# A change to a kernel

A Trainium2 kernel in raw Bass. Each change is traced through the code before it is run; then its result is given, and at the end why.

## The inputs

From the reference program:

~~~python
kernel_name = 'mk_decoder_postln_d1_seqx_r8_3b9038'
~~~

The reference program's inputs, by name, type and shape:

~~~text
x: float32 [4, 256, 256]
itok_BxS_13_99985: int32 [4, 256]
ctx_2048: float32 [4, 256, 256]
L0_attn_Wq: float32 [64, 256]
L0_attn_Wk: float32 [64, 256]
L0_attn_Wv: float32 [256, 256]
L0_attn_Wo: float32 [256, 256]
L0_ffn_Wr: float32 [256, 4]
L0_ffn_br: float32 [4]
L0_ffn_Wg: float32 [4, 256, 1024]
L0_ffn_Wu: float32 [4, 256, 1024]
L0_ffn_Wd: float32 [4, 1024, 256]
~~~

## The kernel

This version passes the check below. Parts that the changes do not touch are left out, as marked.

~~~python
from contextlib import ExitStack
import math
import numpy as np
import concourse.bass as bass
from concourse import mybir
ALU = mybir.AluOpType
ACT = mybir.ActivationFunctionType
AX = mybir.AxisListType
F32 = mybir.dt.float32
F32R = mybir.dt.float32r
BF16 = mybir.dt.bfloat16
I32 = mybir.dt.int32
P = 128
# ... lines 14 to 16 left out
TOKENS = BATCH * SEQ
CHUNKS = TOKENS // P
RANK = 64
E = 4
# ... lines 21 to 25 left out
MOST = (TOKENS + E * (P - 1)) // P
T = MOST - 1
# ... lines 28 to 34 left out
REGION = TOKENS
BLOCKS2 = E * (REGION // P) + 1
PIECE = 512
GU = DK * 2 * FQ
CHUNK = GU + (FQ // P) * D
SLOTS = 3
CW = E + D + E
# ... lines 42 to 50 stand in the diff
ADDED_BY_PE = (T - 2, T - 1)
PAD_PARTS = [(0, 3), (3, 5), (5, 7), (7, REGION // P)]
GROUP_OF = {t: n for n, (a, b) in enumerate(GROUPS) for t in range(a, b)}
GROUP_ENDING = {b - 1: n for n, (a, b) in enumerate(GROUPS)}
def route_kernel(nc, aw, xT_in, x_in, ids_in, wr_in, br_in, ctx_in, ctxn_in, wffn_in, out):
    scr1 = nc.dram_tensor("x1_sorted", (T * P, ROW), F32).ap()
    scr2 = nc.dram_tensor("x2_sorted", (BLOCKS2 * P, ROW), F32).ap()
    with ExitStack() as ctx:
        def sb(name, shape, dt=F32):
            return ctx.enter_context(nc.sbuf_tensor(name, shape, dt))
        def sem(name):
            return ctx.enter_context(nc.semaphore(name))
# ... lines 63 to 72 left out
        ones_f = sb("ones_f", [P, P])
# ... lines 74 to 91 left out
        ends = sb("ends", [P, E, CHUNKS])
# ... lines 93 to 106 left out
        m1cum = sb("m1cum", [P, CHUNKS + 1, E], BF16)
        pos1 = sb("pos1", [P, CHUNKS, E])
        key1 = sb("key1", [P, CHUNKS])
# ... lines 110 to 116 stand in the diff
        nth = sb("nth", [P, BLOCKS])
        begins_half = sb("begins_half", [P, E, CHUNKS])
        by_size = sb("by_size", [P, 2, BLOCKS])
        nth_by_size = sb("nth_by_size", [P, 2 * BLOCKS])
        block_wrap = sb("block_wrap", [P, MOST])
        joint_expert = sb("joint_expert", [P, 2], I32)
# ... lines 123 to 128 stand in the diff
        past = sb("past", [P, MOST, E - 1])
        expert = sb("expert", [P, MOST])
        off1 = sb("off1", [P, MOST], I32)
        off2 = sb("off2", [P, MOST], I32)
        row2 = sb("row2", [P, MOST], I32)
# ... lines 134 to 181 left out
        bank = [ctx.enter_context(nc.psum_tensor(f"bank{i}", [P, 512], F32)) for i in range(8)]
        pQK, pZ, pT, pR1, pW = bank[0], bank[1], bank[4], bank[6], bank[7]
        def pS(b, i):
# ... lines 185 to 191 stand in the diff
        fX = [bank[0], bank[7]]
        fA, fH, fY = [bank[1], bank[5]], [bank[2], bank[6]], [bank[3], bank[4]]
        d_aqk, d_avo, d_xT0, d_xT, d_x, d_ids, d_wr = (
            sem(n) for n in ("d_aqk", "d_avo", "d_xT0", "d_xT", "d_x", "d_ids", "d_wr"))
# ... lines 196 to 202 stand in the diff
        pad_ready = sem("pad_ready")
        ones_ready = sem("ones_ready")
        pads_step, pads_ready = sem("pads_step"), sem("pads_ready")
        wvo_done, wvo_copied = sem("wvo_done"), sem("wvo_copied")
        m1_ready, r1_done, route1 = sem("m1_ready"), sem("r1_done"), sem("route1")
        qk_done, z_done, s_done, t_done, o_done = (sem(n) for n in ("qk_done", "z_done", "s_done", "t_done", "o_done"))
        qk_copied, z_copied, exp_done, aT_copied = (sem(n) for n in ("qk_copied", "z_copied", "exp_done", "aT_copied"))
        negmax_ready, o_read = sem("negmax_ready"), sem("o_read")
        var_ready, rstd_ready, row_ready = sem("var_ready"), sem("rstd_ready"), sem("row_ready")
        split_hi, split_lo, split_lo_dve = sem("split_hi"), sem("split_lo"), sem("split_lo_dve")
        dve_step = sem("dve_step")
        x_done, xhi_done, xlo_done, g_done = (sem(n) for n in ("x_done", "xhi_done", "xlo_done", "g_done"))
        silu_done, h_done, ht_done, hhi_done, hlo_done = (
            sem(n) for n in ("silu_done", "h_done", "ht_done", "hhi_done", "hlo_done"))
        y_done, y_read = sem("y_done"), sem("y_read")
        d_ctxn = sem("d_ctxn")
        br_done, wrc_ready, m_done, router = (
            sem(n) for n in ("br_done", "wrc_ready", "m_done", "router"))
        mT_done, mT_copied = sem("mT_done"), sem("mT_copied")
        aggr_ready, x1_copied, h1_copied = sem("aggr_ready"), sem("x1_copied"), sem("h1_copied")
        ve2_ready, rstd2_ready = sem("ve2_ready"), sem("rstd2_ready")
        tok_moved = sem("tok_moved")
        y_evicted = sem("y_evicted")
        nmr2_ready = sem("nmr2_ready")
        x2_ready, nmr_ready = sem("x2_ready"), sem("nmr_ready")
        logit_ready, mask_ready, r_done, slot_ready = (
            sem(n) for n in ("logit_ready", "mask_ready", "r_done", "slot_ready"))
        tables, row_table = sem("tables"), sem("row_table")
        lshift_ready, lexp_done = sem("lshift_ready"), sem("lexp_done")
        out_ready = sem("out_ready")
# ... lines 233 to 257 left out
        def piece_list(n):
# ... lines 259 to 261 left out
                o = ((q % 2) * E + e) * CHUNK + i * PIECE
                got.append((staged(n, i), w_hi[:, o:o + PIECE], w_lo[:, o:o + PIECE]))
# ... lines 264 to 270 stand in the diff
            if q == NQ - 1:
# ... lines 272 to 278 stand in the diff
        block = ctx.enter_context(nc.Block())
        @block.sync
        def _(sp):
            xT_rows = xT_in.rearrange("p (k n) -> p k n", k=DK)
            def load_chunk(n):
                if n > BESIDE:
                    wait_los_of(sp, n - SLOTS if n > BESIDE + SLOTS else n - SLOTS - 1)
                sp.dma_start(stage[:, slot(n), :], wffn_in[n]).then_inc(d_chunk[slot(n)], 16)
            def load_beside():
                for i in range(PIECES):
                    sp.dma_start(beside[i], wffn_in[BESIDE][:, i * PIECE:(i + 1) * PIECE]).then_inc(d_beside, 16)
            sp.dma_start(awt[:, 0:QKW], aw[:, 0:QKW]).then_inc(d_aqk, 16)
            sp.dma_start(xT[:, :, 0:SEQ], xT_rows[:, :, 0:SEQ]).then_inc(d_xT0, 16)
            sp.dma_start(awt[:, QKW:], aw[:, QKW:]).then_inc(d_avo, 16)
            sp.dma_start(xT[:, :, SEQ:], xT_rows[:, :, SEQ:]).then_inc(d_xT, 16)
            load_chunk(0)
            sp.dma_start(buf[:, 0:CHUNKS, 0:D], x_in.rearrange("p (c d) -> p c d", c=CHUNKS)).then_inc(d_x, 16)
            sp.wait_ge(pad_ready, 1)
# ... lines 297 to 299 left out
            sp.dma_start(ctxn, ctxn_in.rearrange("p (e k f) -> p e k f", e=E, k=DK)).then_inc(d_ctxn, 16)
            load_chunk(2)
            sp.dma_start(ctx4[:, :, :, E:E + D], ctx_in.rearrange("p (e k d) -> p e k d", e=E, k=DK)).then_inc(d_ctx, 16)
# ... lines 303 to 309 left out
            sp.wait_ge(pads_ready, 1)
            load_pads(0)
            def sorted_rows(t):
                sp.dma_start(rows[:, t, :], scr1[t * P:(t + 1) * P, :]).then_inc(d_rows[t], 16)
            sp.wait_ge(d_scat1[0], 16 * 2 * SORTED)
            for t in range(EARLY):
                sorted_rows(t)
            sp.wait_ge(d_scat1[1], 16 * (CHUNKS - 2 * SORTED))
            sp.wait_ge(tables, 1)
            for t in range(EARLY, T):
                sorted_rows(t)
            sp.wait_ge(d_ctx, 16)
            sp.wait_ge(router, 2)
            joint1 = sp.value_load(off1[0:1, JOINT + 1:MOST], min_val=0, max_val=(E - 1) * DK * CW)
            sp.dma_start(ctx_joint, ctx_f[:, bass.ds(joint1, DK * CW)]).then_inc(d_joint, 16)
            for i in range(1, len(PAD_PARTS)):
                load_pads(i)
            sp.dma_start(scr2[E * REGION:BLOCKS2 * P, :], padrow[:]).then_inc(d_init2[-1], 16)
            for n in range(E, E + SLOTS):
                load_chunk(n)
            def first_row(t):
                return sp.value_load(row2[0:1, t:t + 1], min_val=0, max_val=(BLOCKS2 - 1) * P)
# ... lines 332 to 358 stand in the diff
            for n in range(E + SLOTS, NQ * E):
                if n in (2 * E + SLOTS, 3 * E + SLOTS):
# ... lines 361 to 363 left out
            sp.wait_ge(d_out, 16 * T)
        @block.gpsimd
        def _(pool):
            def const(ins):
                ins.then_inc(consts, 1)
                const.n += 1
            const.n = 0
# ... lines 371 to 383 left out
            const(g.memset(buf[:, :, LOG:ROW], 0.0))
            const(g.iota(tile_no[:], pattern=[[1, MOST]], base=0, channel_multiplier=0,
                         allow_small_or_imprecise_dtypes=True))
            const(g.iota(tile_no1[:], pattern=[[1, MOST]], base=1, channel_multiplier=0,
                         allow_small_or_imprecise_dtypes=True))
            const(g.iota(begins[:], pattern=[[REGION, E], [P, CHUNKS]], base=0, channel_multiplier=0,
                         allow_small_or_imprecise_dtypes=True))
            const(g.iota(begins_half[:], pattern=[[REGION, E], [P, CHUNKS]], base=SMALL, channel_multiplier=0,
                         allow_small_or_imprecise_dtypes=True))
            const(g.iota(ends[:], pattern=[[REGION, E], [P, CHUNKS]], base=P, channel_multiplier=0,
                         allow_small_or_imprecise_dtypes=True))
            const(g.iota(expert_of[:].rearrange("p (e c) -> p e c", e=E), pattern=[[1, E], [0, CHUNKS]], base=0,
# ... lines 396 to 403 stand in the diff
            g.memset(padrow[:, TOK:TOK + 1], FAR).then_inc(pad_ready, 1)
            const(g.memset(cap[:, :, 0:1], LOW))
            const(g.memset(tile_no1[:, T:MOST], T + 0.5))
            const(g.affine_select(out=ident[:], in_=ident[:], compare_op=ALU.is_equal, fill=0.0, base=0,
                                  pattern=[[-1, P]], channel_multiplier=1))
            const(g.affine_select(out=below[:], in_=below[:], compare_op=ALU.is_gt, fill=0.0, base=0,
                                  pattern=[[1, P]], channel_multiplier=-1))
            const(g.iota(buf[:, 0:CHUNKS, TOK], pattern=[[P, CHUNKS]], base=0, channel_multiplier=1,
                         allow_small_or_imprecise_dtypes=True))
            assert const.n == CONSTS
# ... lines 414 to 416 left out
            def split(k):
                _, _, src, hi, lo = all_pieces[k]
                pool.wait_ge(split_hi, k + 1)
                g.tensor_tensor(out=lo, in0=src, in1=hi.bitcast(F32), op=ALU.subtract).then_inc(split_lo, 1)
# ... lines 421 to 424 left out
            def scatter1(c):
                pool.wait_ge(row_ready, c + 1)
                g.indirect_dma_start(out=scr1, out_offset=bass.IndirectOffsetOnAxis(ap=slot1[:, c:c + 1], axis=0),
                                     in_=buf[:, c, :], in_offset=None, bounds_check=T * P - 1,
                                     oob_is_err=False).then_inc(d_scat1[c // (2 * SORTED)], 16)
# ... lines 430 to 440 left out
            def move_tokens():
                for t in range(T):
                    pool.wait_ge(d_rows[t], 16)
                g.tensor_scalar(out=choice[:, :, E + 1], in0=rows[:, :, TOK], scalar1=FAR / 2, scalar2=VALID_SCALE,
                                op0=ALU.subtract, op1=ALU.mult).then_inc(tok_moved, 1)
                g.tensor_copy(buf[:, :, TOK], rows[:, :, TOK]).then_inc(tok_moved, 1)
                pool.wait_ge(tok_moved, 2)
            def root2(n):
                a, b = GROUPS[n]
# ... lines 450 to 452 left out
            def scatter2(t):
                pool.wait_ge(slot_ready, GROUP_OF[t] + 1)
# ... lines 455 to 461 stand in the diff
            scatter2(0)
            root2(1)
# ... lines 464 to 469 left out
            pool.wait_ge(d_init2[2], 16)
            scatter2(5)
# ... lines 472 to 478 stand in the diff
                    pool.wait_ge(lshift_ready, 1)
                    g.tensor_tensor(out=lexp[:], in0=base_e[:], in1=lshift[:], op=ALU.pow).then_inc(lexp_done, 1)
                for k in pieces_beside(j):
                    split(k)
            root(LN3, 0, 0)
            for n, t in enumerate(last_order):
# ... lines 485 to 487 left out
                g.indirect_dma_start(out=out, out_offset=bass.IndirectOffsetOnAxis(ap=outidx[:, t:t + 1], axis=0),
                                     in_=buf[:, t, 0:D], in_offset=None, bounds_check=TOKENS - 1,
                                     oob_is_err=False).then_inc(d_out, 16)
        @block.tensor
        def _(pe):
# ... lines 493 to 498 left out
            def idle_products(n):
                for _ in range(n):
                    mm(bank[2][:, :].rearrange("p (a b) -> p a b", a=4), ones[:], idle_rhs, start=True, stop=True)
# ... lines 502 to 513 left out
            pe.wait_ge(consts, CONSTS)
# ... lines 515 to 673 left out
                last.then_inc(y_done, 1)
            def rank(n):
                a, b = GROUPS[n]
# ... lines 677 to 683 stand in the diff
            idle_products(14)
            pe.wait_ge(d_ctx, 16)
            pe.wait_ge(router, 2)
            pe.wait_ge(route1, 1)
            mm(pR[:, :, :], ones[:], base8[:], start=True, stop=False, skip_group_check=True)
            pe.wait_ge(o_read, CHUNKS)
            pe.wait_ge(tables, 1)
            ctx_off(0)
            tx(0)
            for i in range(T + 2):
                if i + 1 < EARLY or EARLY < i + 1 < T:
# ... lines 695 to 697 left out
                if i + 1 == EARLY:
# ... lines 699 to 701 left out
                if i == 9:
                    rank(1)
                if 2 <= i:
                    down(i - 2)
                if i == 10:
# ... lines 707 to 715 stand in the diff
                    pe.wait_ge(xlo_done, t - 1)
                for k in range(DK):
                    last = tr(fX[t % 2][:, k * P:(k + 1) * P], rows[:, t, k * P:(k + 1) * P], ident[:])
                last.then_inc(x_done, 1)
            def w_off(j):
                t = items[j][1]
                offs[j] = pe.value_load(off2[0:1, t:t + 1], min_val=0, max_val=(E - 1) * CHUNK)
                return offs[j]
            def fup(j):
                q, t = items[j]
                if t == JOINT:
                    return fup_joint(j)
                off = w_off(j)
                if t == 0:
                    if q == 0:
                        pe.wait_ge(split_lo_dve, len(LO_BY_DVE))
                    pe.wait_ge(split_lo, (q + 1) * Q_PIECES - len(LO_BY_DVE))
                if q == 0:
                    pe.wait_ge(xlo_done, t + 1)
                if j >= 2:
                    pe.wait_ge(h_done, T + j - 1)
                for k in range(DK):
                    w = bass.ds(off + ((q % 2) * E * CHUNK + k * 2 * FQ), 2 * FQ)
                    last = split_mm(fA[j % 2][:, :], x2s(t, 0)[:, k * P:(k + 1) * P], x2s(t, 1)[:, k * P:(k + 1) * P],
                                    w_hi[:, w], w_lo[:, w], k == 0, k == DK - 1)
                last.then_inc(g_done, 1)
# ... lines 742 to 764 left out
            def fth(j):
                pe.wait_ge(h_done, T + j + 1)
                if j >= 2:
                    pe.wait_ge(hlo_done, j - 1)
                for k in range(FQ // P):
                    last = tr(fH[j % 2][:, k * P:(k + 1) * P], hid[:, (T + j) % 2, k * P:(k + 1) * P], ident[:])
                last.then_inc(ht_done, 1)
            def fdown(j):
                q, t = items[j]
                if t == JOINT:
                    return fdown_joint(j)
                pe.wait_ge(hlo_done, j + 1)
                if j >= 2:
                    pe.wait_ge(y_read, T + j - 1)
                b = j % 2
                off = offs.pop(j)
                for k in range(FQ // P):
                    w = bass.ds(off + ((q % 2) * E * CHUNK + GU + k * D), D)
# ... lines 783 to 812 stand in the diff
            act.dma_start(ids[:], ids_in).then_inc(d_ids, 16)
            act.dma_start(wr[:], wr_in.rearrange("p (k n) -> p k n", k=DK)).then_inc(d_wr, 16)
# ... lines 815 to 834 left out
            def split(k):
                n, _, src, hi, _ = all_pieces[k]
                if n == BESIDE:
                    act.wait_ge(d_beside, 16 * PIECES)
                else:
                    act.wait_ge(d_chunk[slot(n)], 16 * filling(n))
                if n >= E:
                    act.wait_ge(y_done, T + (n // E - 1) * T - 1)
                a(hi, src, ACT.Copy).then_inc(split_hi, 1)
            act.wait_ge(consts, CONSTS)
# ... lines 845 to 907 left out
            def norm2(t):
                act.wait_ge(nmr2_ready, GROUP_OF[t] + 1)
                a(buf[:, t, 0:D], buf[:, t, 0:D], ACT.Identity, bias=nmr2[:, t:t + 1],
                  scale=rstd2[:, t:t + 1]).then_inc(x2_ready, 1)
# ... lines 912 to 917 left out
            for i in range(T + 1):
                if i + 1 < EARLY or EARLY < i + 1 < T:
# ... lines 920 to 922 left out
                if i + 1 == EARLY:
                    x1copy(i + 1)
                if i in NORM_BEFORE_COPY:
                    norm2(NORM_BEFORE_COPY[i])
                if 1 <= i:
                    h1copy(i - 1)
                if i in NORM_BEHIND_COPY:
# ... lines 930 to 937 stand in the diff
                    a(x_joint[:, 0:P], fX[t % 2][:, 0:P], ACT.Copy).then_inc(xhi_done, 1)
                else:
                    a(x2s(t, 0), fX[t % 2][:, 0:D], ACT.Copy).then_inc(xhi_done, 1)
            def fsilu(j):
                act.wait_ge(g_done, T + j + 1)
                act.wait_ge(h_done, T + j - 1)
                a(gate[:, (T + j) % 2, :], fA[j % 2][:, 0:FQ], ACT.Silu).then_inc(silu_done, 1)
            def fhhi(j):
                act.wait_ge(ht_done, T + j + 1)
                act.wait_ge(y_done, T + j - 1)
                if items[j][1] == JOINT:
                    a(h_joint[:, 0:P], fH[j % 2][:, 0:P], ACT.Copy).then_inc(hhi_done, 1)
                else:
                    a(hT[:, j % 2, 0, :], fH[j % 2][:, 0:FQ], ACT.Copy).then_inc(hhi_done, 1)
            def norm_row(n):
                t = last_order[n]
# ... lines 954 to 980 stand in the diff
            steps = [0]
            def step(ins):
                steps[0] += 1
                ins.then_inc(dve_step, 1)
                dve.wait_ge(dve_step, steps[0])
            def per_block(counts):
                return counts.unsqueeze(2).broadcast_to([P, E, CHUNKS])
            def by_expert(row):
                return row.rearrange("p (e c) -> p e c", e=E)
            def running(out, flags):
                step(v.tensor_tensor_scan(out=out, data0=ones32[:, 0:flags.shape[1]], data1=flags, initial=0.0,
                                          op0=ALU.mult, op1=ALU.add))
# ... lines 993 to 995 left out
            def early_chosen():
                step(v.scalar_tensor_tensor(out=flags[:, 0, :], in0=nth[:], scalar=float(EARLY), in1=whole[:],
                                            op0=ALU.is_le, op1=ALU.mult))
# ... lines 999 to 1010 left out
            for c in range(CHUNKS):
                v.tensor_tensor(out=m1cum[:, c + 1, :], in0=m1cum[:, c, :], in1=m1[:, c, :],
                                op=ALU.add).then_inc(m1_ready, 1)
# ... lines 1014 to 1016 left out
            v.scalar_tensor_tensor(out=wrc[:, :, 0:E], in0=pWrSum.unsqueeze(1).broadcast_to([P, DK, E]), scalar=-1.0 / D,
                                   in1=wr[:], op0=ALU.mult, op1=ALU.add).then_inc(wrc_ready, 1)
# ... lines 1019 to 1061 left out
            def row_moments(b, i):
                c = 2 * b + i
                row = buf[:, c, 0:D]
# ... lines 1065 to 1071 left out
            def row_norm(b, i):
                dve.wait_ge(rstd_ready, LN1 + 2 * b + i + 1)
                row = buf[:, 2 * b + i, 0:D]
# ... lines 1075 to 1133 left out
            def shifts(n):
                a, b = GROUPS[n]
                dve.wait_ge(rstd2_ready, n + 1)
                v.scalar_tensor_tensor(out=nmr2[:, a:b], in0=mv2[:, a:b, 0], scalar=-1.0, in1=rstd2[:, a:b],
                                       op0=ALU.mult, op1=ALU.mult).then_inc(nmr2_ready, 1)
            def choose(n):
# ... lines 1140 to 1143 left out
                for t in range(a, b):
                    v.scalar_tensor_tensor(out=choice[:, t, 1:E + 1], in0=buf[:, t, LOG:LOG + E], scalar=rstd2[:, t:t + 1],
                                           in1=br_all[:], op0=ALU.mult, op1=ALU.add).then_inc(logit_ready, 1)
# ... lines 1147 to 1153 left out
                v.tensor_tensor(out=m2[:, a:b, :], in0=at_max[:, a:b, 1:E + 2], in1=at_max[:, a:b, 0:E + 1],
                                op=ALU.subtract).then_inc(mask_ready, 1)
            def place(n):
                a, b = GROUPS[n]
                dve.wait_ge(mask_ready, n + 1)
                dve.wait_ge(r_done, n + 1)
                step(v.tensor_tensor(out=pos2[:, a:b, :], in0=pR[:, a:b, :], in1=m2[:, a:b, :], op=ALU.mult))
                with nc.allow_low_precision(reason="row numbers below 2^21, exact in the sum's fp32"):
                    v.tensor_reduce(out=slot2[:, a:b], in_=pos2[:, a:b, :], axis=AX.X, op=ALU.add).then_inc(slot_ready, 1)
            def block_table(a, b, k, nth, n):
                w = b - a
                step(v.tensor_tensor(out=is_slot[:, a:b, 0:n], in0=nth.unsqueeze(1).broadcast_to([P, w, n]),
                                     in1=tile_no[:, k:k + w].unsqueeze(2).broadcast_to([P, w, n]), op=ALU.is_le))
                step(v.tensor_reduce(out=block_no[:, a:b], in_=is_slot[:, a:b, 0:n], axis=AX.X, op=ALU.add))
            def wrapped(a, b):
                step(v.tensor_scalar(out=block_wrap[:, a:b], in0=block_no[:, a:b], scalar1=float(BLOCKS),
                                     scalar2=float(-BLOCKS), op0=ALU.is_ge, op1=ALU.mult))
                step(v.tensor_tensor(out=block_no[:, a:b], in0=block_no[:, a:b], in1=block_wrap[:, a:b], op=ALU.add))
            def row_table_of(a, b):
                v.scalar_tensor_tensor(out=row2[:, a:b], in0=block_no[:, a:b], scalar=float(P), in1=ones_f[:, 0:b - a],
                                       op0=ALU.mult, op1=ALU.mult).then_inc(row_table, 1)
            def expert_table(a, b):
                w = b - a
                step(v.tensor_tensor(out=past[:, a:b, :], in0=block_no[:, a:b].unsqueeze(2).broadcast_to([P, w, E - 1]),
                                     in1=expert_from[:].unsqueeze(1).broadcast_to([P, w, E - 1]), op=ALU.is_ge))
                step(v.tensor_reduce(out=expert[:, a:b], in_=past[:, a:b, :], axis=AX.X, op=ALU.add))
# ... lines 1180 to 1214 stand in the diff
                    v.tensor_copy(x_joint[:, P:D], fX[t % 2][:, P:D]).then_inc(xlo_done, 1)
                    return
                v.tensor_tensor(out=x2s(t, 1), in0=fX[t % 2][:, 0:D], in1=x2s(t, 0).bitcast(F32),
                                op=ALU.subtract).then_inc(xlo_done, 1)
            def low_part(k):
                _, _, src, hi, lo = all_pieces[k]
                dve.wait_ge(split_hi, k + 1)
                v.tensor_tensor(out=lo, in0=src, in1=hi.bitcast(F32), op=ALU.subtract).then_inc(split_lo_dve, 1)
# ... lines 1223 to 1225 left out
            for i in range(T):
# ... lines 1227 to 1249 left out
                if i == 8:
                    residual(6)
                    variances(2)
                    place(1)
                if i == 9:
# ... lines 1255 to 1279 stand in the diff
                v.tensor_tensor(out=hid[:, (T + j) % 2, :], in0=fA[j % 2][:, FQ:2 * FQ], in1=gate[:, (T + j) % 2, :],
                                op=ALU.mult).then_inc(h_done, 1)
            def fhlo(j):
                dve.wait_ge(hhi_done, j + 1)
                if items[j][1] == JOINT:
                    v.tensor_copy(h_joint[:, P:FQ], fH[j % 2][:, P:FQ]).then_inc(hlo_done, 1)
                    return
                v.tensor_tensor(out=hT[:, j % 2, 1, :], in0=fH[j % 2][:, 0:FQ],
                                in1=hT[:, j % 2, 0, :].bitcast(F32), op=ALU.subtract).then_inc(hlo_done, 1)
            def fsum(j):
                q, t = items[j]
                dve.wait_ge(y_done, T + j + 1)
                if q == 0:
                    v.tensor_copy(acc[:, t, :], fY[j % 2][:, 0:D]).then_inc(y_read, 1)
                elif q < NQ - 1:
                    v.tensor_tensor(out=acc[:, t, :], in0=fY[j % 2][:, 0:D], in1=acc[:, t, :],
                                    op=ALU.add).then_inc(y_read, 1)
                if q == NQ - 2:
                    dve.wait_ge(y_read, T + j + 1)
                    step(v.scalar_tensor_tensor(out=acc[:, t, :], in0=acc[:, t, :], scalar=topw[:, t:t + 1],
                                                in1=rows[:, t, 0:D], op0=ALU.mult, op1=ALU.add))
            def shifted_logits():
# ... lines 1302 to 1306 left out
                v.tensor_tensor(out=lshift[:], in0=logit[:],
                                in1=lmax[:].unsqueeze(2).broadcast_to([P, T, E]), op=ALU.subtract).then_inc(lshift_ready, 1)
# ... lines 1309 to 1313 left out
            def finish(n):
                t = last_order[n]
                dve.wait_ge(y_done, len(items) + n + 1)
                r = buf[:, t, 0:D]
                v.scalar_tensor_tensor(out=r, in0=fY[(len(items) - T + n) % 2][:, 0:D], scalar=topw[:, t:t + 1],
                                       in1=acc[:, t, :], op0=ALU.mult, op1=ALU.add).then_inc(y_read, 1)
                dve.wait_ge(y_read, len(items) + n + 1)
# ... lines 1321 to 1323 left out
            def finish_norm(t):
                dve.wait_ge(rstd_ready, LN3 + t + 1)
                if t >= 2:
# ... lines 1327 to 1353 stand in the diff
                if i == T + 2:
                    gates()
                if i - 2 >= 3 * T and i - 2 < len(items):
# ... lines 1357 to 1395 left out
~~~

## The check

Each version is built for the chip and then run in the instruction-level simulator with its race detector on. The run must end, and the outputs must be finite and agree with the reference within bounds. A version can fail by a data race, a semaphore race, a deadlock, NaN or inf, wrong values, a read of memory that it has not written, or a refusal by the build. The simulator fills memory that was never written with NaN and refuses most reads of bytes that still belong to an earlier tile. The race detector takes semaphore waits and drains, with what follows from them, as order. Queue order serves between TensorE's matmuls and transposes, except in the row-tile case below; on another engine it does not order a compute instruction's write after an earlier compute instruction's read, whatever the distance. It also counts as data races, when nothing orders them, two engines on one PSUM bank and 32-partition quadrant, reads included; two matmuls from different row tiles of one tiling mode into one bank and quadrant; and two Pool instructions in which different Q7 cores both read or both write the same 16 partitions, the cores being counted from each operand's start partition. A wait on an engine's compute instruction covers its earlier compute instructions. Most reads of SBUF or PSUM bytes last written under another tensor's name are refused, padding included.

## Change 1, to the kernel above

~~~diff
--- before.py
+++ after.py
@@ -42,9 +42,11 @@
 EARLY = 3
 JOINT = T - 1
 SMALL = P // 2
-LATE = 2 * EARLY
+FIRST2, THIRD, FOURTH = 2, 3, 4
+LATE = 6
 SORTED = BATCH - 1
-ROUTED = 7
+ROUTED = [5, 7, 8, T]
+STAGE_OF = [sum(t >= n for n in ROUTED) for t in range(T)]
 WHOLE1 = -(-(TOKENS - E * (P - 1)) // P)
 BLOCKS = E * CHUNKS
 GROUPS = [(0, 3), (3, 5), (5, 7), (7, 10)]
@@ -110,7 +112,7 @@
         moved = sb("moved", [P, CHUNKS])
         slot1 = sb("slot1", [P, CHUNKS], I32)
         m2 = sb("m2", [P, T, E + 1], BF16)
-        base8 = sb("base8", [P, T + 2, E + 1], BF16)
+        base8 = sb("base8", [P, T + len(ROUTED), E + 1], BF16)
         pos2 = sb("pos2", [P, T, E + 1])
         slot2 = sb("slot2", [P, T], I32)
         whole = sb("whole", [P, BLOCKS])
@@ -123,6 +125,11 @@
         flags = sb("flags", [P, 4, BLOCKS])
         count4 = sb("count4", [P, 4, BLOCKS])
         slot_of = sb("slot_of", [P, BLOCKS])
+        chosen = sb("chosen", [P, BLOCKS])
+        block_at = sb("block_at", [P, BLOCKS])
+        penalty = sb("penalty", [P, BLOCKS])
+        next_key = sb("next_key", [P, BLOCKS])
+        next_of = sb("next_of", [P, 2])
         shift = sb("shift", [P, BLOCKS + 1])
         step_of = sb("step_of", [P, BLOCKS])
         block_no = sb("block_no", [P, MOST])
@@ -185,7 +192,7 @@
             return bank[2 + i][:, (b % 2) * SEQ:(b % 2 + 1) * SEQ]
         pO = [bank[5], bank[7]]
         pX, pG, pH, pY = [bank[0], bank[7]], [bank[1], bank[5]], bank[2], [bank[3], bank[4]]
-        pR = bank[6][:, 0:(T + 2) * (E + 1)].rearrange("p (t e) -> p t e", e=E + 1)
+        pR = bank[6][:, 0:(T + len(ROUTED)) * (E + 1)].rearrange("p (t e) -> p t e", e=E + 1)
         pWrSum, pBr = bank[5][:, 0:E], bank[5][:, 8:8 + E]
         pM = pR1[:, P:P + DK * P]
         pMT = bank[0][:, 0:D]
@@ -196,7 +203,7 @@
         d_init1, d_init2 = sem("d_init1"), [sem(f"d_init2_{i}") for i in range(len(PAD_PARTS))]
         d_chunk, d_beside = [sem(f"d_chunk{i}") for i in range(SLOTS)], sem("d_beside")
         d_rows = [sem(f"d_rows{t}") for t in range(T)]
-        d_scat1, d_scat2, d_out = [sem(f"d_scat1_{i}") for i in range(2)], [sem(f"d_scat2_{i}") for i in range(2)], sem("d_out")
+        d_scat1, d_scat2, d_out = [sem(f"d_scat1_{i}") for i in range(2)], [sem(f"d_scat2_{i}") for i in range(len(ROUTED))], sem("d_out")
         d_ctx = sem("d_ctx")
         d_w32, d_joint = sem("d_w32"), sem("d_joint")
         consts = sem("consts")
@@ -264,7 +271,7 @@
             return got
         all_pieces = [(n, i) + p for n in range(NQ * E) for i, p in enumerate(piece_list(n))]
         Q_PIECES = E * PIECES
-        share = [[0, 0, 1, 1, 2, 2, 2, 2, 2, 0], [1, 1, 2, 1, 2, 1, 2, 1, 1, 0], [1, 1, 2, 1, 2, 1, 2, 1, 1, 0]]
+        share = [[0, 1, 1, 1, 2, 2, 2, 2, 1, 0], [1, 1, 2, 1, 2, 1, 2, 1, 1, 0], [1, 1, 2, 1, 2, 1, 2, 1, 1, 0]]
         assert all(sum(n) == Q_PIECES and len(n) == T for n in share)
         def pieces_beside(j):
             q, n = divmod(j, T)
@@ -272,7 +279,7 @@
                 return range(0)
             a = (q + 1) * Q_PIECES + sum(share[q][:n])
             return range(a, a + share[q][n])
-        CONSTS = 27
+        CONSTS = 28
         in_order = list(range(T))
         last_order = in_order[:JOINT - 3] + [JOINT] + in_order[JOINT - 3:JOINT]
         items = [(q, t) for q in range(NQ) for t in (last_order if q == NQ - 1 else in_order)]
@@ -332,27 +339,36 @@
             def routed_row(t, r):
                 sp.dma_start(rows[:, t, :], scr2[bass.ds(r, P), :]).then_inc(d_rows[t], 16)
             sp.wait_ge(row_table, 1)
-            r = [first_row(t) for t in range(EARLY)]
-            sp.wait_ge(d_scat2[0], 16 * ROUTED)
-            for t in range(EARLY):
-                routed_row(t, r[t])
+            r0 = first_row(0)
+            sp.wait_ge(d_scat2[0], 16 * ROUTED[0])
+            routed_row(0, r0)
+            routed_row(1, first_row(1))
             sp.wait_ge(row_table, 2)
-            r = [first_row(t) for t in range(EARLY, LATE)]
-            sp.wait_ge(d_scat2[1], 16 * (T - ROUTED))
-            for t in range(EARLY, LATE):
-                routed_row(t, r[t - EARLY])
+            r2 = first_row(2)
+            sp.wait_ge(d_scat2[1], 16 * (ROUTED[1] - ROUTED[0]))
+            routed_row(2, r2)
             sp.wait_ge(row_table, 3)
-            for t in range(LATE, JOINT):
-                routed_row(t, first_row(t))
+            r3 = first_row(3)
+            sp.wait_ge(d_scat2[2], 16 * (ROUTED[2] - ROUTED[1]))
+            routed_row(3, r3)
+            sp.wait_ge(row_table, 4)
+            r = [first_row(t) for t in range(FOURTH, LATE)]
+            sp.wait_ge(d_scat2[3], 16 * (ROUTED[3] - ROUTED[2]))
+            for t in range(FOURTH, LATE):
+                routed_row(t, r[t - FOURTH])
+            sp.wait_ge(row_table, 5)
+            routed_row(LATE, first_row(LATE))
             def load_w32(q):
                 if q >= 1:
                     sp.wait_ge(y_done, T + q * T)
                 of_quarter = wffn_in[q * E:(q + 1) * E].rearrange("e p c -> (e p) c")
                 for h in range(2):
                     sp.dma_start(w32[h], of_quarter[bass.ds(joint[h], P), :]).then_inc(d_w32, 16)
-            sp.wait_ge(row_table, 4)
+            sp.wait_ge(row_table, 6)
             joint = [sp.value_load(joint_expert[0:1, h:h + 1], min_val=0, max_val=(E - 1) * P) for h in range(2)]
             load_w32(0)
+            for t in range(LATE + 1, JOINT):
+                routed_row(t, first_row(t))
             for h in range(2):
                 r = sp.value_load(row2[0:1, JOINT + h:JOINT + h + 1], min_val=0, max_val=(BLOCKS2 - 1) * P)
                 sp.dma_start(rows[h * SMALL:(h + 1) * SMALL, JOINT, :], scr2[bass.ds(r, SMALL), :]).then_inc(d_rows[JOINT], 16)
@@ -396,8 +412,10 @@
                          channel_multiplier=0, allow_small_or_imprecise_dtypes=True))
             const(g.iota(expert_from[:], pattern=[[CHUNKS, E - 1]], base=CHUNKS, channel_multiplier=0,
                          allow_small_or_imprecise_dtypes=True))
+            const(g.iota(block_at[:], pattern=[[1, BLOCKS]], base=0, channel_multiplier=0,
+                         allow_small_or_imprecise_dtypes=True))
             const(g.memset(cap[:], HIGH))
-            const(g.iota(base8[:, :, 0:E], pattern=[[0, T + 2], [REGION // P, E]], base=0, channel_multiplier=0,
+            const(g.iota(base8[:, :, 0:E], pattern=[[0, T + len(ROUTED)], [REGION // P, E]], base=0, channel_multiplier=0,
                          allow_small_or_imprecise_dtypes=True))
             const(g.memset(base8[:, :, E:E + 1], FAR / P))
             pool.wait_ge(consts, const.n)
@@ -455,7 +473,7 @@
                 pool.wait_ge(x2_ready, t + 1)
                 g.indirect_dma_start(out=scr2, out_offset=bass.IndirectOffsetOnAxis(ap=slot2[:, t:t + 1], axis=0),
                                      in_=buf[:, t, :], in_offset=None, bounds_check=E * REGION - 1,
-                                     oob_is_err=False).then_inc(d_scat2[t // ROUTED], 16)
+                                     oob_is_err=False).then_inc(d_scat2[STAGE_OF[t]], 16)
             move_tokens()
             root2(0)
             pool.wait_ge(d_init2[0], 16)
@@ -472,7 +490,7 @@
             scatter2(6)
             root2(3)
             pool.wait_ge(d_init2[3], 32)
-            for t in range(ROUTED, T):
+            for t in range(GROUPS[3][0], T):
                 scatter2(t)
             for j in range(len(items)):
                 if j == T:
@@ -677,7 +695,7 @@
                 pe.wait_ge(mask_ready, n + 1)
                 mm(pR[:, a:b, :], below[:], m2[:, a:b, :], start=False, stop=False, skip_group_check=True)
                 for s in range(a, b):
-                    end = T + 2 if s < ROUTED else T + 1
+                    end = T + len(ROUTED) - STAGE_OF[s]
                     last = mm(pR[:, s + 1:end, :], ones[:], m2[:, s:s + 1, :].broadcast_to([P, end - s - 1, E + 1]),
                               start=False, stop=s == T - 1, skip_group_check=True)
                 last.then_inc(r_done, 1)
@@ -707,9 +725,7 @@
                     rank(2)
                 if i == 6:
                     rank(0)
-            idle_products(20)
-            rank(3)
-            idle_products(6)
+            idle_products(14)
             def ftx(t):
                 pe.wait_ge(d_rows[t], 48 if t == JOINT else 32)
                 if t >= 2:
@@ -783,30 +799,41 @@
                     last = split_mm(fY[j % 2][:, 0:D], hT[:, b, 0, k * P:(k + 1) * P], hT[:, b, 1, k * P:(k + 1) * P],
                                     w_hi[:, w], w_lo[:, w], k == 0, k == FQ // P - 1)
                 last.then_inc(y_done, 1)
+            ftx(0)
+            idle_products(3)
+            rank(3)
+            ftx(1)
             pe.wait_ge(tables, 2)
-            ftx(0)
-            for i in range(len(items) + 2):
-                if i == EARLY:
+            idle_products(2)
+            fup(0)
+            ftx(2)
+            fup(1)
+            fth(0)
+            fup(2)
+            fth(1)
+            fdown(0)
+            fth(2)
+            ftx(3)
+            fdown(1)
+            pe.wait_ge(tables, 3)
+            fup(3)
+            ftx(4)
+            fdown(2)
+            fth(3)
+            ftx(5)
+            fup(4)
+            for i in range(5, len(items) + 2):
+                if i + 1 < JOINT:
+                    ftx(i + 1)
+                if i == 6:
+                    pe.wait_ge(tables, 4)
+                if i < len(items):
+                    fup(i)
+                if i + 1 == JOINT:
+                    ftx(i + 1)
+                if i <= len(items):
                     fth(i - 1)
-                    fdown(i - 2)
-                    ftx(i)
-                    ftx(i + 1)
-                    fdown(i - 1)
-                    pe.wait_ge(tables, 3)
-                    fup(i)
-                else:
-                    if i + 1 < JOINT and i + 1 != EARLY:
-                        ftx(i + 1)
-                    if i == 0:
-                        idle_products(2)
-                    if i < len(items):
-                        fup(i)
-                    if i + 1 == JOINT:
-                        ftx(i + 1)
-                    if 1 <= i <= len(items):
-                        fth(i - 1)
-                    if i >= 2 and i != EARLY + 1:
-                        fdown(i - 2)
+                fdown(i - 2)
         @block.scalar
         def _(act):
             a = nc.scalar.activation
@@ -930,8 +957,6 @@
                     norm2(NORM_BEHIND_COPY[i])
             for t in ADDED_BY_PE:
                 evict(t)
-            for t in range(ROUTED, T):
-                norm2(t)
             def fxhi(t):
                 act.wait_ge(x_done, T + t + 1)
                 if t == JOINT:
@@ -954,27 +979,45 @@
                 act.wait_ge(nmr_ready, n + 1)
                 a(buf[:, t, 0:D], buf[:, t, 0:D], ACT.Identity, bias=nmr[:, n % 2:n % 2 + 1],
                   scale=rstd[:, n % 2, 0:1]).then_inc(out_ready, 1)
+            def splits_beside(i):
+                for k in pieces_beside(i):
+                    split(k)
+            norm2(7)
             fxhi(0)
-            for i in range(len(items) + 4):
-                if i == EARLY:
+            norm2(8)
+            fxhi(1)
+            norm2(9)
+            fsilu(0)
+            fxhi(2)
+            fsilu(1)
+            fhhi(0)
+            splits_beside(0)
+            splits_beside(1)
+            fsilu(2)
+            fhhi(1)
+            fhhi(2)
+            fxhi(3)
+            splits_beside(2)
+            fsilu(3)
+            fxhi(4)
+            fhhi(3)
+            fxhi(5)
+            splits_beside(3)
+            fsilu(4)
+            splits_beside(4)
+            for i in range(5, len(items) + 4):
+                if i + 1 < JOINT:
+                    fxhi(i + 1)
+                if i < len(items):
+                    fsilu(i)
+                if i + 1 == JOINT:
+                    fxhi(i + 1)
+                if i <= len(items):
                     fhhi(i - 1)
-                    fxhi(i)
-                    fxhi(i + 1)
-                    fsilu(i)
-                else:
-                    if i + 1 < JOINT and i + 1 != EARLY:
-                        fxhi(i + 1)
-                    if i < len(items):
-                        fsilu(i)
-                    if i + 1 == JOINT:
-                        fxhi(i + 1)
-                    if 1 <= i <= len(items):
-                        fhhi(i - 1)
                 if i - 4 >= len(items) - T:
                     norm_row(i - 4 - (len(items) - T))
                 if i < len(items):
-                    for k in pieces_beside(i):
-                        split(k)
+                    splits_beside(i)
         @block.vector
         def _(dve):
             v = nc.vector
@@ -1180,35 +1223,63 @@
             def offset_table(a, b):
                 v.scalar_tensor_tensor(out=off2[:, a:b], in0=expert[:, a:b], scalar=float(CHUNK), in1=ones_f[:, 0:b - a],
                                        op0=ALU.mult, op1=ALU.mult).then_inc(tables, 1)
-            def early_whole():
-                dve.wait_ge(r_done, GROUP_OF[ROUTED - 1] + 1)
-                step(v.tensor_tensor(out=by_expert(whole[:]), in0=per_block(pR[:, T + 1, 0:E]), in1=ends[:], op=ALU.is_ge))
-            def early_table():
+            def whole_of(row, group):
+                dve.wait_ge(r_done, group + 1)
+                step(v.tensor_tensor(out=by_expert(whole[:]), in0=per_block(pR[:, row, 0:E]), in1=ends[:], op=ALU.is_ge))
+            def first_whole():
+                whole_of(T + 3, GROUP_OF[ROUTED[0] - 1])
                 running(nth[:], whole[:])
-                block_table(0, EARLY, 0, nth[:], BLOCKS)
-                row_table_of(0, EARLY)
+            def first_table():
+                block_table(0, FIRST2, 0, nth[:], BLOCKS)
+                row_table_of(0, FIRST2)
+            def first_chosen():
+                step(v.scalar_tensor_tensor(out=chosen[:], in0=nth[:], scalar=float(FIRST2), in1=whole[:],
+                                            op0=ALU.is_le, op1=ALU.mult))
+            def penalties():
+                step(v.scalar_tensor_tensor(out=penalty[:], in0=chosen[:], scalar=2.0 * BLOCKS, in1=block_at[:],
+                                            op0=ALU.mult, op1=ALU.add))
+            def next_row(t, row, group):
+                c = t - FIRST2
+                whole_of(row, group)
+                step(v.scalar_tensor_tensor(out=next_key[:], in0=whole[:], scalar=-2.0 * BLOCKS, in1=penalty[:],
+                                            op0=ALU.mult, op1=ALU.add))
+                step(v.tensor_reduce(out=next_of[:, c:c + 1], in_=next_key[:], axis=AX.X, op=ALU.min))
+                step(v.scalar_tensor_tensor(out=block_no[:, t:t + 1], in0=next_of[:, c:c + 1], scalar=2.0 * BLOCKS,
+                                            in1=ones_f[:, 0:1], op0=ALU.add, op1=ALU.mult))
+                row_table_of(t, t + 1)
+            def next_chosen(t):
+                c = t - FIRST2
+                step(v.scalar_tensor_tensor(out=chosen[:], in0=next_key[:], scalar=next_of[:, c:c + 1], in1=chosen[:],
+                                            op0=ALU.is_equal, op1=ALU.add))
             def early_offsets():
-                dve.wait_ge(row_table, 1)
-                expert_table(0, EARLY)
-                offset_table(0, EARLY)
+                dve.wait_ge(row_table, 2)
+                expert_table(0, THIRD)
+                offset_table(0, THIRD)
             def late_counts():
                 counts = per_block(pR[:, T, 0:E])
-                step(v.tensor_tensor(out=by_expert(by_size[:, 0, :]), in0=counts, in1=begins_half[:], op=ALU.is_gt))
+                step(v.tensor_tensor(out=by_expert(whole[:]), in0=counts, in1=begins_half[:], op=ALU.is_gt))
                 step(v.tensor_tensor(out=by_expert(by_size[:, 1, :]), in0=counts, in1=begins[:], op=ALU.is_gt))
-                step(v.tensor_tensor(out=by_size[:, 1, :], in0=by_size[:, 1, :], in1=by_size[:, 0, :], op=ALU.subtract))
-                step(v.tensor_tensor(out=by_size[:, 0, :], in0=by_size[:, 0, :], in1=flags[:, 0, :], op=ALU.subtract))
+                step(v.tensor_tensor(out=by_size[:, 0, :], in0=whole[:], in1=chosen[:], op=ALU.subtract))
+            def large_blocks():
+                running(nth[:], by_size[:, 0, :])
+                block_table(FOURTH, LATE, 0, nth[:], BLOCKS)
+            def middle_offsets():
+                dve.wait_ge(row_table, 4)
+                expert_table(THIRD, LATE)
+                offset_table(THIRD, LATE)
+            def late_order():
+                step(v.tensor_tensor(out=by_size[:, 1, :], in0=by_size[:, 1, :], in1=whole[:], op=ALU.subtract))
                 running(nth_by_size[:], by_size[:].rearrange("p s j -> p (s j)"))
-            def late_blocks(a, b):
-                block_table(a, b, a - EARLY, nth_by_size[:], 2 * BLOCKS)
-            def late_rows(a, b):
-                wrapped(a, b)
-                row_table_of(a, b)
+            def late_rows():
+                block_table(LATE, MOST, LATE - FOURTH, nth_by_size[:], 2 * BLOCKS)
+                wrapped(LATE, MOST)
+                row_table_of(LATE, MOST)
             def late_offsets():
-                dve.wait_ge(row_table, 3)
-                expert_table(EARLY, MOST)
-                offset_table(EARLY, JOINT)
+                dve.wait_ge(row_table, 5)
+                expert_table(LATE, MOST)
                 v.scalar_tensor_tensor(out=joint_expert[:], in0=expert[:, JOINT:MOST], scalar=float(P),
                                        in1=ones_f[:, 0:2], op0=ALU.mult, op1=ALU.mult).then_inc(row_table, 1)
+                offset_table(LATE, JOINT)
             def fxlo(t):
                 dve.wait_ge(xhi_done, t + 1)
                 if t == JOINT:
@@ -1255,25 +1326,28 @@
                     shifts(2)
                     choose(2)
                     residual_sum(7)
+            first_whole()
             place(2)
+            first_table()
             residual_moments(7)
-            early_whole()
-            early_table()
             evicted_stats(8)
             evicted_stats(9)
             evicted_moments(8)
             evicted_moments(9)
             variances(3)
-            early_offsets()
+            first_chosen()
+            penalties()
+            next_row(2, T + 2, GROUP_OF[ROUTED[1] - 1])
             shifts(3)
             choose(3)
+            early_offsets()
+            fxlo(0)
             place(3)
-            early_chosen()
-            late_counts()
-            fxlo(0)
+            next_chosen(2)
+            penalties()
             fxlo(1)
-            late_blocks(EARLY, LATE)
-            late_rows(EARLY, LATE)
+            next_row(3, T + 1, GROUP_OF[ROUTED[2] - 1])
+            next_chosen(3)
             def fhidden(j):
                 dve.wait_ge(silu_done, T + j + 1)
                 dve.wait_ge(ht_done, T + j - 1)
@@ -1327,27 +1401,39 @@
                     dve.wait_ge(out_ready, t - 1)
                 v.scalar_tensor_tensor(out=nmr[:, t % 2:t % 2 + 1], in0=mv[:, t % 2, 0, 0:1], scalar=-1.0,
                                        in1=rstd[:, t % 2, 0:1], op0=ALU.mult, op1=ALU.mult).then_inc(nmr_ready, 1)
-            for i in range(len(items) + 3):
-                if i == EARLY:
+            fhidden(0)
+            late_counts()
+            fxlo(2)
+            large_blocks()
+            fhidden(1)
+            row_table_of(FOURTH, LATE)
+            fhlo(0)
+            middle_offsets()
+            fhidden(2)
+            fhlo(1)
+            late_order()
+            fhlo(2)
+            fxlo(3)
+            fsum(0)
+            late_rows()
+            fhidden(3)
+            fxlo(4)
+            fsum(1)
+            fhlo(3)
+            late_offsets()
+            fxlo(5)
+            fhidden(4)
+            fsum(2)
+            for i in range(5, len(items) + 3):
+                if i + 1 < JOINT:
+                    fxlo(i + 1)
+                if i < len(items):
+                    fhidden(i)
+                if i + 1 == JOINT:
+                    fxlo(i + 1)
+                if i <= len(items):
                     fhlo(i - 1)
-                    fxlo(i)
-                    fxlo(i + 1)
-                    fhidden(i)
-                else:
-                    if 1 <= i and i + 1 < JOINT and i + 1 != EARLY:
-                        fxlo(i + 1)
-                    if i == 1:
-                        late_blocks(LATE, MOST)
-                    if i < len(items):
-                        fhidden(i)
-                    if i + 1 == JOINT:
-                        fxlo(i + 1)
-                    if 1 <= i <= len(items):
-                        fhlo(i - 1)
-                if i == 1:
-                    late_rows(LATE, MOST)
-                    late_offsets()
-                if 2 <= i <= len(items) + 1 - T:
+                if i <= len(items) + 1 - T:
                     fsum(i - 2)
                 if i == T - 1:
                     shifted_logits()
~~~

### Trace

1. Hunks in order.
- Constants: `LATE = 6`, `ROUTED = [5, 7, 8, T]`, new `STAGE_OF`, `FIRST2, THIRD, FOURTH = 2, 3, 4`.
- `base8` and `pR` (bank 6) grow from T+2 to T+4 rows.
- New SBUF: `chosen`, `block_at`, `penalty`, `next_key`, `next_of`.
- `d_scat2` gets four semaphores; `share[0]` shifts; `CONSTS = 28` with one new iota.
- SP: staged row loads, `row_table` waits 1 to 6.
- Pool: `scatter2` increments `d_scat2[STAGE_OF[t]]`.
- PE: `rank` end rows; `rank(3)` moves behind `ftx(0)`; unrolled prologue, `tables` waits 2 to 4.
- ACT: `norm2(7..9)` interleaved with `fxhi`; unrolled prologue.
- DVE: new table functions reading `pR` rows T to T+3; unrolled prologue.

2. Numbers. `share` rows have length T and `GROUPS` ends at 10, so T = 10, MOST = 11, JOINT = 9. MOST = 11 with E = 4 gives TOKENS = 1024, CHUNKS = 8, BLOCKS = 32. `STAGE_OF` = [0,0,0,0,0,1,1,2,3,3]. `share[0]` sums to 12, as before. `pR` is 14×5 = 70 columns, inside one bank. One `const` added, 27+1 = 28. The new SBUF is about 0.5 KiB per partition; the total cannot be formed.

3. Scatter semaphores. Increments per semaphore: 5, 2, 1, 2 scatters, so 80, 32, 16, 32. SP waits `16*5`, `16*2`, `16*1`, `16*2`. Each wait is the full count of its semaphore, so no partial set of increments meets it.

4. `rank` rows. `end = 14 - STAGE_OF[s]`: s = 0..4 writes rows up to 13; s = 5, 6 up to 12; s = 7 up to 11; s = 8, 9 up to 10. Row 13 counts tiles 0–4, row 12 tiles 0–6, row 11 tiles 0–7, row 10 all. `whole_of(T+3, GROUP_OF[4]=1)` waits `r_done` 2; `(T+2, 2)` waits 3; `(T+1, GROUP_OF[7]=3)` waits 4. Each row is complete at its wait, and SP's matching `d_scat2` wait covers the same tiles.

5. Counters. `row_table` increments in DVE order: `first_table` 1, `next_row(2)` 2, `next_row(3)` 3, `row_table_of(4,6)` 4, `late_rows` 5, `late_offsets` 6; these match SP's waits and `early_offsets` (2), `middle_offsets` (4), `late_offsets` (5). `tables`: 2 early (tiles 0–2, `fup(0..2)`), 3 middle (tiles 3–5, `fup(3..5)`), 4 late (before `fup(6)`). In `late_offsets` the `joint_expert` write now precedes `offset_table`, so `tables` 4 covers it as well.

6. Bank 6 against `rank`: can DVE read `pR` while a `rank` matmul writes the bank? The Trainium skill, "PSUM — Partial Sum Buffer", states that two engines on one bank and quadrant collide even at different columns.
- `first_whole` reads row 13 after `r_done` 2. The next writer is `rank(2)`, which waits `mask_ready` 3 from `choose(2)`. DVE order is `choose(2)` (in the loop, i == 9), `residual_sum(7)`, `first_whole()`, `place(2)`.
- So `choose(2)` is issued before `first_whole`. `rank(2)` can start once `mask_ready` reaches 3, and `whole_of` waits only `r_done` ≥ 2, already met in `place(1)`. The wait for 3 comes in `place(2)`, after the read.
- Does `residual_sum(7)` order it? Its body is left out. PE: `if 2 <= i: down(i - 2)` precedes `if i == 10:` ... `rank(2)`. So `down(7)` runs at i = 9, `down(8)` then `rank(2)` at i = 10. A wait for tile 7's `y_done` covers PE up to i = 9, not `rank(2)`.
- Does `rank(2)` wait for something after `first_whole`? The printed `rank` has only `pe.wait_ge(mask_ready, n + 1)`. `down(8)` before it may wait on `y_read`; its lines are left out. Tiles 8 and 9 are evicted by ACT, and the `y_read` for `fY`-style double buffering would be tile 6's, or tile 7's from `residual_sum(7)`, both issued before `first_whole`.
- In the earlier code the first read after `choose(2)` was `place(2)` with `r_done` 3, and `early_whole` also waited `GROUP_OF[6]+1` = 3. The change lowers that wait to 2 and moves the read ahead of `place(2)`.
- Finding: the DVE read of `pR[:, 13, 0:E]` and the `rank(2)` writes to rows 5–12 of bank 6, all 128 partitions, have no ordering. The columns differ; bank and quadrant are the same.

7. Bank 6 against `fth(1)`. `fH[1] = bank[6]`. `fth(1)` waits `h_done` T+2, from `fhidden(1)`. DVE order: `fhidden(0)`, `late_counts()`, `fxlo(2)`, `large_blocks()`, `fhidden(1)`. `late_counts` is the last reader of `pR`, and its `step` waits finish before `fhidden(1)`. `next_row(2)` reads row 12 with a `step` before `choose(3)`, which gates `rank(3)`. `place(3)`, `next_row(3)` wait `r_done` 4. These are ordered.

8. Deadlock in the prologue? `ftx(0)` needs `d_rows[0]` 32: `row_table` 1 and scatters 0–4, none behind `rank(3)`. `rank(3)` needs `choose(3)`, which precedes `fxlo(0)`. `ftx(1)` follows `routed_row(1)`. `ftx(2)` needs `xlo_done` 1, `row_table` 2 and scatters 5, 6, before `root2(3)`. `ftx(3)` needs scatter 7: `norm2(7)` after `shifts(3)`, `place(3)` after `rank(3)`. `fhlo(2)` needs `fhhi(2)`, which waits `y_done` T+1 from `fdown(0)`, issued before `fth(2)`. `fth(2)` waits `hlo_done` 1. `fdown(2)` waits `y_read` T+1 from `fsum(0)`, after `fxlo(3)`; `fth(3)` needs `fhidden(3)`. `fhhi(3)` needs `fdown(1)`. `ftx(5)` waits `xlo_done` 4. No cycle turns up.

9. DRAM `scr2`. SP reads a dynamic block, `scr2[bass.ds(r, P), :]`, after only `d_scat2[0]`, while scatters 5–9 still write. Chosen blocks are whole by the count of tiles already scattered, so later scatters land on higher rows of that expert. This holds only if at least two blocks are whole after 5 tiles. The selection `next_key` min gives value `block − 64` for an unchosen whole block; if none exists `block_no` exceeds 32. Whether any data lead there is not settled here.

10. New SBUF names. `chosen` is written by `first_chosen` before `penalties`; `penalty` before `next_row`; `block_at` by a `const` iota. Rewrites of `whole`, `nth`, `penalty`, `next_key` follow readers that each end in `step`. `expert` is read without `step` by `offset_table(0,3)` and rewritten only on columns 3 upward. `rows[:, t]` overwrite by `routed_row(0)`: SP's wait on scatters 0–4 follows `move_tokens` and the tile 0–4 residuals.

11. Weighing. Counts, semaphores and the prologue order close. The one open fault is step 6: `first_whole` reads bank 6 under `r_done` ≥ 2 after `choose(2)` has released `rank(2)`, and no printed wait orders the two on any schedule. It comes before the open question of step 9. The bodies of `residual_sum` and `down` are left out, which leaves some room. The forecast is a PSUM bank conflict between DVE and TensorE on bank 6, reported as a data race.

Verdict before the run: it fails with a data race (chance of passing: 22 in 100).

### Result

The version failed with a data race.

~~~text
PsumBankConflict: PSUM bank conflict (core 0): PE WRITE(bank6) and the earlier DVE READ(bank6) both use PSUM bank 6, partitions 0-31, and nothing orders them: the earlier instruction is DVE instruction #166 and engine PE is only synchronized with DVE instructions through #164.
Prior Instruction I-4542 : DVE TensorTensor wait:S[r_done]>=2 out=[dt.float32@whole_set:[[32, 128], [1, 32]]] in=[dt.float32@bank6_set+65:[[512, 128], [1, 4], [0, 8]], dt.float32@ends_set:[[32, 128], [1, 32]]] op=AluOpType.is_ge  update:S[dve_step]++1
Current Instruction I-1314 :  PE Matmult wait:S[mask_ready]>=3 out=[dt.float32@bank6_set+25:[[512, 128], [1, 10]]] in=[dt.bfloat16@m2_set+25:[[50, 128], [1, 10]], dt.bfloat16@below_set:[[128, 128], [1, 128]]] start_tensor_calc=False stop_tensor_calc=False tile_size=(128, 128) tile_position=(0, 0) 
~~~

## Trying a fix

Step 6 found it. I-4542 is `whole_of(T + 3, ...)` in `first_whole()`, reading bank6 column 65, row 13, under `r_done` 2. I-1314 is `rank(2)` writing from column 25 under `mask_ready` 3. The read must precede `choose(2)`, whose increment releases that write.

~~~diff
--- before.py
+++ after.py
@@ -1324,8 +1324,8 @@
                     place(1)
                 if i == 9:
+                    first_whole()
                     shifts(2)
                     choose(2)
                     residual_sum(7)
-            first_whole()
             place(2)
             first_table()
~~~

`place(1)` at i == 8 already waits `r_done` 2, so row 13 is complete and the move adds no circular wait. Both instructions of `first_whole()` end in `step`, before `choose(2)` raises `mask_ready` to 3, so `rank(2)` follows the read. `next_row(2, ...)` already precedes `choose(3)`. No count or space changes. What remains is a second fault in the long prologue, or the block choice of step 9, which this run could not reach. Chance of passing: 77 in 100.

The patched version passed the check.

The pass confirms that the early read of row 13 can stay under `r_done` 2 once it precedes `choose(2)`; it does not clear the block choice of step 9 for other inputs, and the patched version was not run on a chip. The patch cures the fault. That the read must precede `choose(2)` was put too strictly: a wait for `r_done` 3 before the read would also have ordered the two. `choose(2)` now also follows the `running` scan, which touches only SBUF and did not have to move.

## Why change 1 failed

The rule comes from the check and from the Trainium skill, "PSUM — Partial Sum Buffer": two engines on one bank and quadrant collide at any address, so disjoint columns do not help.

In the original kernel `early_whole` stood after `place(2)` and waited for `r_done` 3, so the matmuls of `rank(2)` had finished before it read.

A chip would be exposed too: by the skill, overlapping accesses raise a collision error and the reader can get wrong data; whether they overlap there is not run.

The trace in hindsight. Step 6 decided it and holds. It rested in part on left-out lines, the bodies of `residual_sum` and `down`, and guessed at the `y_read` count; the message settles that none of them orders TensorE behind the read. Steps 8 and 10 also leaned partly on left-out lines. Step 9's block selection is the same in the patched version, and the risk it raised did not fire for these inputs. Whether the risk exists is not settled: 640 real rows over four experts always leave at least two whole blocks (640 − 4 × 127 = 132 > 128), and the lines that decide how much padding the first five tiles hold are left out.

To carry over. When a change lowers the wait on a VectorE or ScalarE read of a PSUM bank or moves the read earlier, find the next matmul into that bank and quadrant, at any columns. Check that the increment releasing the matmul comes after the read has completed, or that the read waits for the matmul.
